# A change to a kernel

A Trainium2 kernel in raw Bass. Each change is traced through the code before it is run; then its result is given, and at the end why.

## The inputs

From the reference program:

~~~python
kernel_name = 'mk_metaformer_d2_conv_nhwc1024_r4_06e03b'
~~~

The reference program's inputs, by name, type and shape:

~~~text
x: float32 [16, 16, 16, 256]
L0_conv_t: float32 [16]
L0_conv_weights1: float32 [16, 16, 16, 2]
L0_conv_ke_weights: float32 [4, 8, 32]
L0_conv_ke_bias: float32 [1, 1, 32]
L0_ffn_router_w: float32 [8, 256]
L0_ffn_gate_w: float32 [8, 512, 256]
L0_ffn_up_w: float32 [8, 512, 256]
L0_ffn_down_w: float32 [8, 256, 512]
L1_conv_entry_w: float32 [3, 3, 256, 128]
L1_conv_entry_s: float32 [128]
L1_conv_entry_b: float32 [128]
L1_conv_vqk_w: float32 [128, 16]
L1_conv_vqk_s: float32 [16]
L1_conv_vqk_b: float32 [16]
L1_conv_hqk_w: float32 [128, 16]
L1_conv_hqk_s: float32 [16]
L1_conv_hqk_b: float32 [16]
L1_conv_val_w: float32 [128, 128]
L1_conv_val_s: float32 [128]
L1_conv_val_b: float32 [128]
L1_conv_vca_w0: float32 [128, 32]
L1_conv_vca_wh: float32 [4, 32, 32]
L1_conv_vca_we: float32 [32, 128]
L1_conv_hca_w0: float32 [128, 32]
L1_conv_hca_wh: float32 [4, 32, 32]
L1_conv_hca_we: float32 [32, 128]
L1_conv_end_w: float32 [128, 128]
L1_conv_end_s: float32 [128]
L1_conv_end_b: float32 [128]
L1_conv_il_w: float32 [256, 128]
L1_conv_il_s: float32 [128]
L1_conv_il_b: float32 [128]
L1_ffn_w_router: float32 [8, 256]
L1_ffn_w1_stack: float32 [8, 256, 256]
L1_ffn_w2_stack: float32 [8, 256, 256]
L1_ffn_ws1: float32 [512, 256]
L1_ffn_ws2: float32 [256, 512]
~~~

## The kernel

This version passes the check below. Parts that the changes do not touch are left out, as marked.

~~~python
from contextlib import ExitStack
import numpy as np
import concourse.bass as bass
from concourse import mybir
ALU = mybir.AluOpType
ACT = mybir.ActivationFunctionType
AX_X = mybir.AxisListType.X
F32 = mybir.dt.float32
I32 = mybir.dt.int32
HALF = mybir.dt.float32r
P = 128
IMAGES, ROWS, COLS, C = 16, 16, 16, 256
TOKENS = IMAGES * ROWS * COLS
TILES = TOKENS // P
KC = C // P
HALVES = TILES // IMAGES
ROWS_T = ROWS // HALVES
MODES = 16
E = 8
ROUTE_M = 32
I0, I1, IS = 512, 256, 512
SPLIT_K = 2
F = 128
# ... lines 24 to 31 left out
CHUNKS, CHUNK_T = 4, 8
RING = 2
# ... lines 34 to 36 left out
def constants():
# ... lines 38 to 46 left out
    parts["ident"] = np.eye(P)
# ... lines 48 to 58 left out
    parts["freq"] = np.pad(freq[:, None], ((0, P - 2 * MODES), (0, 0)))
    parts["phase"] = np.pad(np.where(j >= MODES, np.pi / 2, 0.0)[:, None], ((0, P - 2 * MODES), (0, 0)))
    head = (np.arange(COLS)[None, :] % 4 == j[:, None] // 8)
    parts["head"] = np.pad(head, ((0, P - 2 * MODES), (0, 0)))
    for name, group in (("same_col", np.arange(P) % 8), ("same_row", np.arange(P) // COLS)):
# ... lines 64 to 66 left out
        parts[name + "_l"] = np.pad(left, ((0, P - 9), (0, 0)))
        parts[name + "_r"] = np.pad(right, ((0, P - 9), (0, 0)))
    arrays, where = {}, {}
    for name, a in parts.items():
        a = np.asarray(a, np.float32)
        kind = "konst_mix" if name in ("dft", "idft", "freq", "phase", "head", "row_of") else "konst_attn" if name[:5] == "same_" else "konst"
        at = sum(other.shape[1] for other in arrays.get(kind, []))
        where[name] = (kind, at, a.shape[1])
# ... lines 75 to 83 left out
def build(nc, A, out):
    _, where = constants()
    ctx = ExitStack()
    with ctx:
# ... lines 88 to 95 left out
        def sb(name, shape, dt=F32, on=ctx, side=None):
            return on.enter_context(nc.sbuf_tensor(name, shape, dt, side=side))
        def pb(name, width, on=ctx):
            return on.enter_context(nc.psum_tensor(name, [P, width], F32))
        konst = {}
        def place_tables(kind, on=ctx):
            konst[kind] = sb(f"{kind}_sb", [P, sum(w for k, _, w in where.values() if k == kind)], on=on)
        place_tables("konst")
        def K(name, parts=P):
            kind, at, w = where[name]
            return konst[kind][0:parts, at:at + w]
        x_life = ExitStack()
        x_res = sb("x_res", [P, TILES * C], on=x_life, side="right")
        x_dram = nc.dram_tensor("x_rows", (P, TILES * C), F32, kind="Internal").ap()
        h_dram = nc.dram_tensor("h_rows", (TOKENS, C), F32, kind="Internal").ap()
# ... lines 111 to 117 stand in the diff
        twice_mean = sb("twice_mean", [P, CHUNK_T])
        var_eps = sb("var_eps", [P, CHUNK_T])
        sqrt_v = sb("sqrt_v", [P, CHUNK_T])
# ... lines 121 to 123 left out
        choices = sb("choices", [P, HALVES * P])
        w_top = choices[:, 0:2 * TILES]
        pos_i = choices[:, 2 * TILES:4 * TILES].bitcast(I32)
        ids_i = choices[:, 4 * TILES:4 * TILES + TABLE_T].bitcast(I32)
        experts_i = sb("experts_i", [1, WORDS], I32)
        moe0, moe0_right = ExitStack(), ExitStack()
        with ExitStack() as raw:
            gate0_raw, up0_raw = (sb(f"{name}0_raw", [P, E * KC * I0], on=raw) for name in ("gate", "up"))
        gate0_low, up0_low = (sb(f"{name}0_low", [P, E * KC * I0], HALF, on=moe0) for name in ("gate", "up"))
        loads = {n: nc.alloc_semaphore(name=f"loaded_{n}") for n in ("konst_mix", "konst", *(f"x{c}" for c in range(CHUNKS)), *(f"xt{c}" for c in range(CHUNKS)), "spectral", "router0", "gate0_0", "gate0_1", "up0", "down0", "down0_plain", "router1", "conv", "attn")}
        def x_tile(j, width=C, n=1):
# ... lines 135 to 143 left out
        class Halves:
# ... lines 145 to 148 left out
            def share(self, n):
                left = len(self.pieces) - self.first
                each = -(-left // (IMAGES - 1))
# ... lines 152 to 160 left out
            def high(self, act, n):
# ... lines 162 to 165 left out
                nc.scalar.activation(self.pieces[n][1], self.whole(n), ACT.Copy).then_inc(self.high_done, 1)
            def low(self, dve, n):
                dve.wait_ge(self.high_done, n + 1)
                low_half(nc.vector, self.pieces[n][2], self.whole(n), self.pieces[n][1]).then_inc(self.low_done, 1)
# ... lines 170 to 175 stand in the diff
            def __init__(self, tag, on):
                self.work, *self.one_hot = [sb(f"{tag}_{n}", [P, TILES * E], on=on) for n in ("work", "one_hot0", "one_hot1")]
                self.top = [sb(f"{tag}_top{k}", [P, TILES], on=on) for k in range(2)]
                self.row = sb(f"{tag}_row", [P, TILES], on=on)
            def select(self, chain, n, logits):
                part = PARTS[n]
                tiles = slice(*part)
# ... lines 183 to 189 stand in the diff
                    chain(nc.vector.tensor_tensor(by_token(work, part), of, over_e(top[k]), ALU.is_equal))
                    chain(nc.vector.tensor_tensor(by_token(work, part), by_token(work, part), over_j(K("first_wins"), part), ALU.mult))
                    chain(nc.vector.reduce_max(row[:, tiles], by_token(work, part), AX_X))
                    chain(nc.vector.tensor_tensor(by_token(one_hot[k], part), by_token(work, part), over_e(row), ALU.is_equal))
                    if k == 0:
                        chain(nc.vector.scalar_tensor_tensor(out=by_token(masked, part), in0=by_token(one_hot[0], part), scalar=-BIG,
                                                             in1=logits, op0=ALU.mult, op1=ALU.add))
        def router_front(tag, choice, w_router, load, halves, logits_ps, first):
            with ExitStack() as on:
                s = {n: sem(f"{tag}_{n}") for n in ("var", "sqrt", "rstd", "xn_dve", "xn_act", "transposed", "copied", "routed", "logits_sb", "logits", "chain", "spilled")}
# ... lines 200 to 207 stand in the diff
                def _(sp):
                    rows = h_dram.rearrange("(j p) c -> p j c", p=P)
                    first(sp)
                    for n in range(IMAGES):
# ... lines 212 to 217 left out
                    sp.wait_ge(s["spilled"], IMAGES * 16)
                    for b in range(RING):
                        sp.wait_ge(s_stored[b], IMAGES // RING * 16)
                @block.scalar
                def _(act):
# ... lines 223 to 232 left out
                                             scale=rstds[:, t:t + 1]).then_inc(s["xn_act"], 1)
                    def copy(n):
                        act.wait_ge(s["transposed"], n + 1)
# ... lines 236 to 248 stand in the diff
                    for n in range(IMAGES):
# ... lines 250 to 261 stand in the diff
                        pe.wait_ge(s["xn_dve"], n + 1)
                        pe.wait_ge(s["xn_act"], n + 1)
                        if n >= RING:
                            pe.wait_ge(s["copied"], n - RING + 1)
                        for kc in range(KC):
                            for h in range(HALVES):
                                last = nc.tensor.transpose(bankT[n % RING][:, (kc * HALVES + h) * P:(kc * HALVES + h + 1) * P],
                                                           xn[n % RING][:, h * C + kc * P:h * C + (kc + 1) * P], K("ident"))
# ... lines 270 to 298 stand in the diff
                    st = stats[:, :].rearrange("p (t f) -> p t f", f=6)
                    def variances(c):
                        for t in range(CHUNK_T):
                            last = nc.vector.bn_stats(stats[:, 6 * t:6 * t + 6], x_tile(c * CHUNK_T + t))
# ... lines 303 to 311 left out
                    def deviations(c):
                        tiles = slice(c * CHUNK_T, (c + 1) * CHUNK_T)
# ... lines 314 to 318 left out
                        chain(nc.vector.tensor_tensor(rstds[:, tiles], rstd[:, :], newton[:, :], ALU.mult))
                        nc.vector.tensor_tensor(shift[:, tiles], twice_mean[:, :], rstds[:, tiles], ALU.mult).then_inc(s["rstd"], 1)
# ... lines 321 to 331 left out
                    for n in range(IMAGES):
                        if n + 1 < IMAGES and (n + 1) % 4:
# ... lines 334 to 336 left out
                        if n % 4 == 0 and n // 4 + 1 < CHUNKS:
                            variances(n // 4 + 1)
                        if n % 4 == 2 and n // 4 + 1 < CHUNKS:
# ... lines 340 to 347 stand in the diff
                s = {n: sem(f"{tag}_{n}") for n in ("tail_chain", "apart", "exp", "totals", "bases", "words", "packed", "filled")}
                s_equal, s_one_hot, s_spread = ([sem(f"{tag}_{n}{k}") for k in range(2)] for n in ("equal", "one_hot", "spread"))
                one_hot, top, row = choice.one_hot, choice.top, choice.row
                sums_ps = pb(f"{tag}_sums", 512, on=tail)
                ids_ps = pb(f"{tag}_ids", TABLE_T, on=tail)
                words_ps = pb(f"{tag}_words", 512, on=tail)
# ... lines 354 to 365 left out
                def tokens(t, at, width):
                    return t[:, at:at + BATCH].unsqueeze(2).broadcast_to([P, BATCH, width])
# ... lines 368 to 374 left out
                def _(act):
                    act.wait_ge(s["apart"], 1)
                    nc.scalar.activation(share[:, :], apart[:, :], ACT.Exp).then_inc(s["exp"], 1)
                    for n in range(TILES // BATCH):
                        for k in range(2):
                            act.wait_ge(s_equal[k], n + 1)
                            for i in range(BATCH):
                                part = at_tile[k][n % RING][:, i * TABLE_T:(i + 1) * TABLE_T]
                                last = nc.scalar.activation(part, part.bitcast(F32), ACT.Copy, scale=token[:, n * BATCH + i:n * BATCH + i + 1])
                            last.then_inc(s_one_hot[k], 1)
                @block.tensor
                def _(pe):
                    pe.wait_ge(s["totals"], 1)
                    totals = count[:, :].rearrange("p (e j) -> p e j", e=E)[:, :, TILES - 1]
                    nc.tensor.matmul(sums_ps[:, 0:E], K("before"), totals, start=True, stop=True)
                    nc.tensor.matmul(sums_ps[:, E:2 * E], K("ones"), totals, start=True, stop=True).then_inc(s["bases"], 1)
                    nc.tensor.matmul(ids_ps[:, :], K("ident"), zeros[:, :], start=True, stop=False)
# ... lines 392 to 398 left out
                    nc.tensor.matmul(ids_ps[:, :], K("ident"), zeros[:, :], start=False, stop=True).then_inc(s["filled"], 1)
                    pe.wait_ge(s["words"], 1)
                    nc.tensor.matmul(words_ps[0:1, 0:WORDS], etile[:, :], K("words"), start=True, stop=True).then_inc(s["packed"], 1)
                @block.vector
                def _(dve):
                    chain = Chain(dve, s["tail_chain"])
                    choice.select(chain, 1, logits)
                    nc.vector.memset(zeros[:, :], 0.0)
                    chain(nc.vector.tensor_tensor(by_token(chosen), by_token(one_hot[0]), by_token(one_hot[1]), ALU.add))
                    for e in range(E):
                        last = nc.vector.tensor_tensor_scan(count[:, e * TILES:(e + 1) * TILES], zeros[:, 0:TILES],
                                                            by_token(chosen)[:, :, e], 0.0, ALU.add, ALU.add)
                    last.then_inc(s["totals"], 1)
                    nc.vector.tensor_tensor(apart[:, :], top[1][:, :], top[0][:, :], ALU.subtract).then_inc(s["apart"], 1)
                    nc.vector.tensor_scalar(token[:, :], K("tile_base"), K("column"), None, ALU.add)
# ... lines 414 to 421 left out
                    chain(nc.vector.tensor_tensor(by_token(chosen), count[:, :].rearrange("p (e j) -> p j e", e=E),
                                                  over_j(offset[:, :]), ALU.add))
                    for k in range(2):
                        chain(nc.vector.tensor_tensor(one_hot[k][:, :], one_hot[k][:, :], chosen[:, :], ALU.mult))
                        chain(nc.vector.reduce_sum(pos[:, k * TILES:(k + 1) * TILES], by_token(one_hot[k]), AX_X))
# ... lines 427 to 431 left out
                    for n in range(TILES // BATCH):
                        for k in range(2):
# ... lines 434 to 436 left out
                            nc.vector.tensor_tensor(table(at_tile[k][n % RING]), K("ramp")[:, 0:TABLE_T].unsqueeze(1).broadcast_to([P, BATCH, TABLE_T]),
                                                    tokens(slot_tile, at_j, TABLE_T), ALU.is_equal)
                            nc.vector.tensor_tensor(table(at_row[k][n % RING]), K("ramp").unsqueeze(1).broadcast_to([P, BATCH, P]),
# ... lines 440 to 445 left out
                    chain(nc.vector.tensor_scalar(past[:, :], ends[:, :], K("column"), None, ALU.is_le))
# ... lines 447 to 452 left out
        def mlp(tag, n_tiles, hidden, up, down, gate=None, load=(), experts=True, sink=None, plain=None, follow=None):
            KI = hidden // P
            DEPTH = ROUND_T
            on = ExitStack()
            with on:
# ... lines 458 to 463 left out
                def operand(name, width, w):
                    dt = F32 if len(w) == 1 else HALF
                    return [[sb(f"{tag}_{name}{b}_{part}", [P, width], dt, on=on) for part in range(len(w))] for b in range(RING)]
                rows = [sb(f"{tag}_rows_sb{g}", [P, C], on=on) for g in range(DEPTH)]
                DEPTH_R = 2 * DEPTH
                routed = [sb(f"{tag}_routed_sb{g}", [P, C], on=on) for g in range(DEPTH_R)] if not experts else None
# ... lines 470 to 474 left out
                bankH = pb(f"{tag}_bankH", 512, on=on)
                bankA = pb(f"{tag}_bankA", 512, on=on)
                bankG = [pb(f"{tag}_bankG{b}", 512, on=on) for b in range(RING)]
                bankU = [pb(f"{tag}_bankU{b}", 512, on=on) for b in range(RING)] if gate is not None else bankG
                bankY = [pb(f"{tag}_bankY{b}", 512, on=on) for b in range(RING)]
# ... lines 480 to 488 left out
                def _(pool):
# ... lines 490 to 495 left out
                    else:
                        for j in range(n_tiles):
                            for k in range(2):
# ... lines 499 to 501 left out
                                nc.gpsimd.indirect_dma_start(
                                    routed[u % DEPTH_R][:, :], None, y_dram,
# ... lines 504 to 541 left out
                def _(pe):
# ... lines 543 to 547 left out
                    def turn_h(t, i):
                        pe.wait_ge(s_rows[i % DEPTH], (t - i) * (16 // DEPTH) + (i // DEPTH + 1) * 16)
                        pe.wait_ge(s["h_copied"], t + 1)
                        for kc in range(KC):
                            last = nc.tensor.transpose(bankH[:, kc * P:(kc + 1) * P], rows[i % DEPTH][:, kc * P:(kc + 1) * P], K("ident"))
                        last.then_inc(s["h_turned"], 1)
                    def turn_a(t, i):
                        pe.wait_ge(s["a"], t + 1 + RING)
                        pe.wait_ge(s["a_copied"], t + 1)
                        for k in range(KI):
                            last = nc.tensor.transpose(bankA[:, k * P:(k + 1) * P], a_sb[i % RING][:, k * P:(k + 1) * P], K("ident"))
# ... lines 559 to 608 left out
                def _(act):
                    act.sem_inc(s["h_copied"], 1)
                    act.sem_inc(s["y_copied"], RING)
                    def copy_h(t, i):
                        act.wait_ge(s["h_turned"], t + 1)
                        act.wait_ge(s["up"], t + 1)
                        nc.scalar.activation(hT[i % RING][0][:, :], bankH[:, 0:C], ACT.Copy) \
# ... lines 616 to 624 left out
                    def copy_a(t, i):
# ... lines 626 to 629 left out
                        nc.scalar.activation(aT[i % RING][0][:, :], bankA[:, 0:KS * P], ACT.Copy).then_inc(s["a_high"], 1)
                    def copy_y(t, i):
                        act.wait_ge(s["down"], t + 1 + RING)
                        act.wait_ge(s_stored[i % RING], (t - i) * (16 // RING) + i // RING * 16 + 16)
                        nc.scalar.activation(y_sb[i % RING][:, :], bankY[i % RING][:, 0:C], ACT.Copy).then_inc(s["y_copied"], 1)
# ... lines 635 to 707 left out
        class SharedLead:
            GROUP = 4
            GROUPS = TILES // GROUP
            KI = IS // P
            N = GROUP * P
# ... lines 713 to 720 left out
            def load(self, sp, g):
# ... lines 722 to 725 left out
                width = KC * self.N
                sp.dma_start(self.hT_raw[g % RING][:, :], ht_dram[:, g * width:(g + 1) * width]).then_inc(self.s_raw[g % RING], 16)
            def high_h(self, act, g):
# ... lines 729 to 733 left out
                nc.scalar.activation(self.hT[g % RING][0][:, :], self.hT_raw[g % RING][:, :], ACT.Copy).then_inc(self.s["h_high"], 1)
# ... lines 735 to 750 left out
        def shared(lead, ws2):
            GROUP, GROUPS, KI, N = lead.GROUP, lead.GROUPS, lead.KI, lead.N
            LEAD = KI + 2
            DEPTH = 8
            AHEAD_Y = DEPTH // 2
            with ExitStack() as on:
                s = dict(lead.s, **{n: sem(f"shared_{n}") for n in ("square", "a_high", "a_low", "down", "sum", "added", "stored")})
                s_routed = [sem(f"shared_routed{g}") for g in range(DEPTH)]
                routed = [sb(f"shared_y{g}", [P, C], on=on) for g in range(DEPTH)]
# ... lines 760 to 786 left out
                def _(pe):
                    def project_back(t):
# ... lines 789 to 792 left out
                        for k in range(KI):
                            at = k * N + t % GROUP * P
# ... lines 795 to 803 left out
                def _(act):
                    def activate(c):
# ... lines 806 to 815 left out
                        nc.scalar.activation(aT[g % RING][0][:, k * N:(k + 1) * N], a[k][:, :], ACT.Copy).then_inc(s["a_high"], 1)
# ... lines 817 to 856 left out
        def attention(on):
            PAIRS = IMAGES // 2
            PT = 2 * HALVES
            BATCH = IMAGES // 2
            GATE = 5
            W2 = COLS + 2
            IMG = (ROWS + 2) * W2
# ... lines 864 to 870 left out
            s.update({f"f_{n}": sem(f"moe1_{n}") for n in ("var", "log", "root", "xn", "turned", "copied", "logits", "logits_t", "turned_back", "kept")})
# ... lines 872 to 893 left out
            xT = sb("moe1_xT", [P, KC * 512], on=on)
            logits_t = sb("moe1_logits_t", [P, P], on=on)
# ... lines 896 to 956 left out
            def image(part, kc, n):
                at = (n // 2 % RING * KC + kc) * 2 * IMG + n % 2 * IMG
# ... lines 959 to 964 left out
            def _(sp):
# ... lines 966 to 976 left out
                for i in range(0, PAIRS + DRAIN):
# ... lines 978 to 991 left out
                    if has(i - 5):
                        width = KC * 512
                        sp.wait_ge(s["f_copied"], 2 * (i - 5) + 2)
                        sp.dma_start(ht_dram[:, (i - 5) * width:(i - 4) * width], xT[:, :]).then_inc(s_turned_out, 16)
# ... lines 996 to 1000 left out
                for b in range(RING):
                    sp.wait_ge(s_stored[b], IMAGES // RING * 16)
# ... lines 1003 to 1014 left out
            def _(pe):
                def turn(p, n):
# ... lines 1017 to 1023 left out
                    for kc in range(KC):
                        for h in range(HALVES):
                            at = (n * HALVES + h) * C + kc * P
                            last = nc.tensor.transpose(bankT[:, (kc * HALVES + h) * P:(kc * HALVES + h + 1) * P], xn_p[:, at:at + P], K("ident"))
                    last.then_inc(s["turned"], 1)
                def convolve(p, first, end):
# ... lines 1030 to 1036 left out
                    for step in range(first, end):
# ... lines 1038 to 1041 left out
                        at = ((dr * 3 + dc) * KC + kc) * F
# ... lines 1043 to 1081 left out
                        last = nc.tensor.transpose(bankP[ax][:, t * P:(t + 1) * P], expo[ax][:, t * P:(t + 1) * P], K("ident"))
# ... lines 1083 to 1121 left out
                        last = nc.tensor.transpose(bankX[:, t * P:(t + 1) * P], gated[:, t * P:(t + 1) * P], K("ident"))
# ... lines 1123 to 1131 left out
                def branch(i):
# ... lines 1133 to 1139 left out
                    for kc in range(KC):
                        at = kc * IMAGES + b * BATCH
                        last = nc.tensor.matmul(dst, pooled[:, at:at + BATCH], il_w[:, kc * F:(kc + 1) * F], start=False, stop=(kc == KC - 1))
                    last.then_inc(s["branch"], 1)
                def turn_rows(p, n):
# ... lines 1145 to 1148 left out
                    pe.wait_ge(s["lows"], min(2 * (p + 5) + 2, IMAGES))
# ... lines 1150 to 1168 left out
                def turn_logits(p):
                    if not has(p):
                        return
                    pe.wait_ge(s["f_logits_t"], p + 1)
                    nc.tensor.transpose(bankX[:, 0:P], logits_t[:, :], K("ident")).then_inc(s["f_turned_back"], 1)
# ... lines 1174 to 1226 left out
            def _(act):
                def normalise(p, tiles=WHOLE):
                    if not has(p):
                        return
                    act.wait_ge(s["rstd"], batch(p, tiles) + 1)
# ... lines 1232 to 1237 left out
                def roots(p, f, tiles=WHOLE):
                    cols = slice(tiles[0], tiles[-1] + 1)
                    if has(p):
                        act.wait_ge(s["var"], batch(p, tiles) + 1)
# ... lines 1242 to 1245 left out
                    if has(p):
                        act.wait_ge(s["log"], batch(p, tiles) + 1)
# ... lines 1248 to 1271 left out
                def copy_rows(p, n):
# ... lines 1273 to 1278 left out
                    nc.scalar.activation(xT[:, :].rearrange("p (k x) -> p k x", k=KC)[:, :, n * 256:(n + 1) * 256],
                                         bankT[:, :].rearrange("p (k x) -> p k x", k=KC), ACT.Copy).then_inc(s["f_copied"], 1)
                def copy_logits(p):
                    if not has(p):
                        return
                    act.wait_ge(s["f_logits"], p + 1)
                    nc.scalar.activation(logits_t[:, :], bankX[:, 0:P], ACT.Copy).then_inc(s["f_logits_t"], 1)
# ... lines 1286 to 1317 left out
                def copy_along(p):
# ... lines 1319 to 1323 left out
                    nc.scalar.activation(att_along[p % RING][:, :], bankP["along"][:, :], ACT.Copy).then_inc(s["along_sb"], 1)
                def copy_gated(p):
# ... lines 1326 to 1328 left out
                    nc.scalar.activation(val2[:, :], bankX[:, :], ACT.Copy).then_inc(s["gated_sb"], 1)
                def copy_feat2(p):
# ... lines 1331 to 1335 left out
                    nc.scalar.activation(feat2[:, :], bankX[:, :], ACT.Copy).then_inc(s["feat2"], 1)
                nc.scalar.preload_act_table_set("natural_log_exp_and_others")
                act.wait_ge(loads["conv"], 16)
                for n in range(W_PARTS):
                    nc.scalar.activation(w_half[0][:, w_part(n)], w_raw[:, w_part(n)], ACT.Copy).then_inc(s["w_high"], 1)
# ... lines 1341 to 1347 left out
                for i in range(0, PAIRS + DRAIN):
# ... lines 1349 to 1360 left out
                    copy_logits(i - 5)
# ... lines 1362 to 1372 left out
            def _(dve):
                chain = Chain(dve, s["chain"])
                def add_routed(p, k, tiles):
# ... lines 1376 to 1379 left out
                    for t in tiles:
# ... lines 1381 to 1386 left out
                def statistics(p, tiles=WHOLE):
                    if not has(p):
                        return
                    cols = slice(tiles[0], tiles[-1] + 1)
                    dve.wait_ge(s["sum"], place(p, 1, tiles[-1]) + 1)
                    for t in tiles:
# ... lines 1393 to 1403 left out
                def deviations(p, tiles=WHOLE):
                    if not has(p):
                        return
                    cols = slice(tiles[0], tiles[-1] + 1)
                    if p:
                        dve.wait_ge(s["xn"], p + 1)
                    dve.wait_ge(s["root"], batch(p, tiles) + 1)
# ... lines 1411 to 1555 left out
                def keep_logits(p):
# ... lines 1557 to 1559 left out
                    last = nc.vector.tensor_copy(logits1[:, p * PT * E:(p + 1) * PT * E].rearrange("p (t e) -> p t e", e=E),
                                                 bankX[:, 0:P].rearrange("p (t m) -> p t m", m=ROUTE_M)[:, :, 0:E])
                    last.then_inc(s["f_kept"], 1)
                def tables():
                    dve.wait_ge(loads["attn"], ATTN_LOADS * 16)
                    for ax in AXES:
                        for side in range(2):
                            last = nc.vector.tensor_copy(mask[ax][side][:, :], K(f"{table[ax]}_{'lr'[side]}", 9))
# ... lines 1568 to 1573 left out
                    nc.vector.tensor_copy(ones2[:, :], K("ones", 2))
                    chain(nc.vector.tensor_copy(bias_part[0][:, :], bias_raw[:, :]))
                    chain(low_half(nc.vector, bias_part[1][:, :], bias_raw[:, :], bias_part[0][:, :]))
                    chain(nc.vector.tensor_scalar(bias_raw[:, :], bias_part[0][:, :].bitcast(F32), K("ident", 2)[:, 0:1], None, ALU.mult))
                    nc.vector.scalar_tensor_tensor(out=bias_rows[:, :], in0=bias_part[1][:, :].bitcast(F32), scalar=K("ident", 2)[:, 1:2], in1=bias_raw[:, :],
# ... lines 1579 to 1613 left out
                JOINS = {(4, 0): (0,), (4, 1): (1, 2), (5, 1): (3,), (8, 0): (4,), (8, 1): (5,), (9, 1): (6, 7)}
                for i in range(0, PAIRS + DRAIN):
                    sum_rows(i - 2)
# ... lines 1617 to 1623 stand in the diff
                        join(p)
                    row_stats(i - 4, 0)
                    add_routed(i + 2, 0, range(PT // 2, PT))
# ... lines 1627 to 1663 left out
        with ExitStack() as on:
            HALF_T = TILES // 2
            HALF_B = IMAGES // 2
# ... lines 1667 to 1672 left out
            with ExitStack() as held:
                xT = sb("mix_xT", [P, KC * TOKENS], on=held)
# ... lines 1675 to 1697 left out
            gate0_high, up0_high = (sb(f"{name}0_high", [P, E * KC * I0], HALF, on=moe0) for name in ("gate", "up"))
            step = 1024
            weight_pieces = [((loads[where], 16), high[:, at:at + step], low[:, at:at + step], raw_w[:, at:at + step])
                             for name, high, low, raw_w in (("gate0", gate0_high, gate0_low, gate0_raw), ("up0", up0_high, up0_low, up0_raw))
                             for at in range(0, E * KC * I0, step)
                             for where in ([f"gate0_{at // (E * KC * I0 // 2)}"] if name == "gate0" else ["up0"])]
            halves0 = Halves("w0", weight_pieces, first=GATE_PIECES)
            bankT = [pb(f"mix_bankT{b}", 512, on=on) for b in range(RING)]
            spec_ps = pb("mix_spec", TILES * 2 * MODES, on=on)
            mix_ps = pb("mix_mix", MODES * 2 * TILES, on=on)
            small_ps = pb("mix_small", 512, on=on)
# ... lines 1709 to 1716 left out
            def _(sp):
                sp.dma_start(spectral[:, :], A["spectral"]).then_inc(loads["spectral"], 16)
                tokens = TOKENS // CHUNKS
                for c in range(CHUNKS):
                    sp.dma_start(xT[:, :].rearrange("p (k t) -> p k t", k=KC)[:, :, c * tokens:(c + 1) * tokens],
                                 A["xt"].rearrange("p (k t) -> p k t", k=KC)[:, :, c * tokens:(c + 1) * tokens]).then_inc(loads[f"xt{c}"], 16)
                    sp.dma_start(x_tile(c * CHUNK_T, n=CHUNK_T), A["x"][:, c * CHUNK_T * C:(c + 1) * CHUNK_T * C]).then_inc(loads[f"x{c}"], 16)
                sp.dma_start(router0[:, :], A["L0_ffn_router_w"]).then_inc(loads["router0"], 16)
# ... lines 1725 to 1730 left out
            def _(act):
                for kind in ("konst_mix", "konst"):
                    act.dma_start(konst[kind][:, :], A[kind]).then_inc(loads[kind], 16)
                def block_diagonal(r, w3, rows=range(ROWS_T)):
                    for t in rows:
                        last = nc.scalar.activation(bd[r][:, :].rearrange("p (m t o) -> p m t o", t=ROWS_T, o=COLS)[:, :, t, :], w3, ACT.Copy,
                                                    scale=K("row_of")[:, t:t + 1])
                    if rows[-1] == ROWS_T - 1:
                        last.then_inc(s["block_diag"], 1)
                def copy_columns(o):
# ... lines 1741 to 1743 left out
                    nc.scalar.activation(columns[o % RING][:, :], bankT[o % RING][0:2 * MODES, :], ACT.Copy).then_inc(s["columns"], 1)
# ... lines 1745 to 1776 left out
                for g in range(2):
                    act.wait_ge(s["turned"], g + 1)
                    nc.scalar.activation(turned[0][:, g * 512:(g + 1) * 512], bankT[g][:, :], ACT.Copy).then_inc(s["turned_high"], 1)
            @block.vector
            def _(dve):
# ... lines 1782 to 1784 left out
                so5 = spec[:, :].rearrange("p (m v b h) -> p v b h m", v=3, b=IMAGES, h=HALVES)
# ... lines 1786 to 1788 left out
                def gather_stats(c):
                    dve.wait_ge(loads[f"x{c}"], 16)
                    for t in range(CHUNK_T):
                        at = 6 * (c % 2 * CHUNK_T + t)
                        last = nc.vector.bn_stats(stats_h[:, at:at + 6], x_tile(c * CHUNK_T + t))
                    return last
                def variances(half, last):
                    tiles = slice(half * HALF_T, (half + 1) * HALF_T)
# ... lines 1797 to 1800 left out
                    nc.vector.tensor_scalar(means[:, tiles], twice_h[:, :], 0.5, None, ALU.mult)
# ... lines 1802 to 1805 left out
                def deviations(half):
                    tiles = slice(half * HALF_T, (half + 1) * HALF_T)
# ... lines 1808 to 1812 left out
                    chain(nc.vector.tensor_tensor(rstds[:, tiles], rstd_h[:, :], newton_h[:, :], ALU.mult))
                def normalise(half):
                    tiles = slice(half * HALF_T, (half + 1) * HALF_T)
                    dve.wait_ge(s["dft"], (half + 1) * (BLOCKS // 2))
                    nc.vector.scalar_tensor_tensor(out=dc_h[:, :], in0=means[:, tiles], scalar=-float(C), in1=ps_tile[:, tiles, 0],
                                                   op0=ALU.mult, op1=ALU.add)
                    chain(nc.vector.tensor_tensor(by_tile[:, tiles, :], ps_tile[:, tiles, :],
                                                  rstds[:, tiles].unsqueeze(2).broadcast_to([P, HALF_T, 2 * MODES]), ALU.mult))
                    chain(nc.vector.tensor_tensor(by_tile[:, tiles, 0], dc_h[:, :], rstds[:, tiles], ALU.mult))
                def spectrum(half, m0, m1):
# ... lines 1823 to 1828 left out
                    for n, (r, w) in enumerate(((0, 0), (1, 1), (0, 1), (1, 0))):
# ... lines 1830 to 1837 left out
                freq, phase = K("freq", 2 * MODES), K("phase", 2 * MODES)
# ... lines 1839 to 1856 left out
                nc.vector.tensor_tensor(emb_x[:, :].rearrange("j (t i) -> j t i", i=COLS),
                                        emb[:, :].unsqueeze(2).broadcast_to([2 * MODES, ROWS, COLS]),
                                        K("head", 2 * MODES).unsqueeze(1).broadcast_to([2 * MODES, ROWS, COLS]),
# ... lines 1860 to 1875 left out
                chain(nc.vector.tensor_copy(idft[0][:, :], K("idft")))
                low_half(nc.vector, idft[1][:, :], K("idft"), idft[0][:, :])
# ... lines 1878 to 1892 left out
                mp = mix_ps[:, :].rearrange("p (m r b h) -> p r b h m", r=2, b=IMAGES, h=HALVES)
                sc = scaled[:, :].rearrange("p (b h r m) -> p r b h m", h=HALVES, r=2, m=MODES)
                for g in range(2):
# ... lines 1896 to 1899 left out
                    for r in range(2):
                        nc.vector.tensor_tensor(sc[:, r, :, :, modes], mp[:, r, :, :, modes],
                                                rn[:, :, modes].unsqueeze(1).broadcast_to([P, IMAGES, HALVES, GROUP_M]),
# ... lines 1903 to 1907 left out
                for n in range(IMAGES):
# ... lines 1909 to 1913 left out
            def _(pe):
                dft = K("dft").rearrange("p (k f) -> p k f", k=KC)
                def transform(o):
# ... lines 1917 to 1920 left out
                    for kc in range(KC):
                        last = nc.tensor.matmul(bankT[o % RING][0:2 * MODES, :], dft[:, kc, :], xT[:, kc * TOKENS + o * 512:kc * TOKENS + (o + 1) * 512],
                                                start=(kc == 0), stop=(kc == KC - 1))
                    last.then_inc(s["rows"], 1)
                def turn_columns(o):
                    pe.wait_ge(s["columns"], o + 1)
                    for t in range(4):
                        j = o * 4 + t
                        last = nc.tensor.transpose(spec_ps[:, j * 32:(j + 1) * 32], columns[o % RING][:, t * P:(t + 1) * P], K("ident", 2 * MODES)[:, 0:2 * MODES])
# ... lines 1930 to 1958 left out
                for g in range(8):
                    last = nc.tensor.transpose(bankT[g // 4][:, g % 4 * P:(g % 4 + 1) * P], scaled[:, g * P:(g + 1) * P],
                                               K("ident"))
                    if g % 4 == 3:
                        last.then_inc(s["turned"], 1)
                for n in range(IMAGES):
# ... lines 1965 to 1974 left out
        down0_high = sb("down0_high", [P, E * SPLIT_K * C], HALF, on=moe0)
        with ExitStack() as raw:
            down0_raw = sb("down0_raw", [P, E * SPLIT_K * C], on=raw)
        down0_low = sb("down0_low", [P, E * SPLIT_K * C], HALF, on=moe0)
# ... lines 1979 to 1986 left out
        def load_plain(sp):
            for k in range(SPLIT_K, I0 // P):
                sp.dma_start(down0_plain[k - SPLIT_K][:, :].rearrange("p (e c) -> p e c", e=E), by_expert[:, :, k, :]).then_inc(loads["down0_plain"], 16)
        weight_pieces.extend(((loads["down0"], 16), down0_high[:, at:at + step], down0_low[:, at:at + step], down0_raw[:, at:at + step])
# ... lines 1991 to 2000 stand in the diff
        moe0.close()
        clear_semaphores()
        x_res = sb("x_res1", [P, TILES * C], side="right")
# ... lines 2004 to 2013 left out
        router1 = sb("router1_sb", [P, KC * ROUTE_M])
# ... lines 2015 to 2023 left out
        routing = ExitStack()
        choice = Choice("moe1", routing)
        logits1 = sb("moe1_logits", [P, TILES * E], on=routing)
        def halves_of(name, width):
            return [sb(f"{name}_{n}", [P, width], HALF, side="right") for n in range(2)]
        up1 = halves_of("up1", E * KC * I1)
        down1, ws1, ws2 = [], [], []
        with ExitStack() as on:
# ... lines 2032 to 2038 stand in the diff
            shared(lead, ws2)
def padded_pair(v, h, axis):
    pad = [(0, 0), (0, 0)]
    pad[axis] = (0, 32 - G)
    return np.ascontiguousarray(np.concatenate([np.pad(v, pad), np.pad(h, pad)], axis))
def block_diagonal(v, h):
    return np.ascontiguousarray(np.concatenate([np.concatenate([v, np.zeros_like(v)], 1), np.concatenate([np.zeros_like(h), h], 1)], 0))
def by_contracted_row(w):
    e, o, c = w.shape
    return np.ascontiguousarray(w.reshape(e, o, c // P, P).transpose(3, 0, 2, 1).reshape(P, -1))
def layouts(inputs):
    a = {k: np.asarray(v) for k, v in inputs.items()}
    t = np.ascontiguousarray
    return {
# ... lines 2053 to 2069 left out
        "out_rows": t(np.concatenate([a[f"L1_conv_{n}"] for n in ("end_s", "il_s", "val_s", "end_b", "il_b", "val_b")])[None]),
        "L1_ffn_w_router": by_contracted_row(np.pad(a["L1_ffn_w_router"], ((0, ROUTE_M - E), (0, 0)))[None]),
        "L1_ffn_ws1": by_contracted_row(a["L1_ffn_ws1"][None]),
# ... lines 2073 to 2079 stand in the diff
    }
def kernel(**inputs):
    import concourse.bacc as bacc
# ... lines 2083 to 2089 left out
    return r.results[0]["out"].reshape(IMAGES, ROWS, COLS, C)
~~~

## The check

Each version is built for the chip and then run in the instruction-level simulator with its race detector on. The run must end, and the outputs must be finite and agree with the reference within bounds. A version can fail by a data race, a semaphore race, a deadlock, NaN or inf, wrong values, a read of memory that it has not written, or a refusal by the build. The simulator fills memory that was never written with NaN and refuses most reads of bytes that still belong to an earlier tile.

## Change 1, to the kernel above

~~~diff
--- before.py
+++ after.py
@@ -111,7 +111,7 @@
         branch_dram = nc.dram_tensor("branch_rows", (IMAGES, F), F32, kind="Internal").ap()
         ht_dram = nc.dram_tensor("h_turned", (P, KC * TOKENS), F32, kind="Internal").ap()
         y_dram = nc.dram_tensor("y_rows", (SLOT_TILES * P, C), F32, kind="Internal").ap()
-        router0 = sb("router0_sb", [P, KC * E])
+        router0 = sb("router0_sb", [P, KC * ROUTE_M])
         stats = sb("stats", [P, CHUNK_T * 6])
         means = sb("means", [P, TILES])
         rstds = sb("rstds", [P, TILES])
@@ -170,6 +170,8 @@
         PARTS = ((0, 3 * TILES // 4), (3 * TILES // 4, TILES))
         def by_token(t, part=(0, TILES)):
             return t[:, part[0] * E:part[1] * E].rearrange("p (j e) -> p j e", e=E)
+        def by_pair(t, tiles):
+            return t[:, 0:tiles * ROUTE_M].rearrange("p (j m) -> p j m", m=ROUTE_M)[:, :, 0:E]
         def over_j(t, part=(0, TILES)):
             return t.unsqueeze(1).broadcast_to([P, part[1] - part[0], E])
         class Choice:
@@ -183,7 +185,6 @@
                 work, one_hot, masked, top, row = self.work, self.one_hot, self.one_hot[1], self.top, self.row
                 def over_e(t):
                     return t[:, tiles].unsqueeze(2).broadcast_to([P, part[1] - part[0], E])
-                logits = logits.rearrange("p (j e) -> p j e", e=E)
                 for k in range(2):
                     of = logits if k == 0 else by_token(masked, part)
                     chain(nc.vector.reduce_max(top[k][:, tiles], of, AX_X))
@@ -200,8 +201,8 @@
                 s_stored = [sem(f"{tag}_stored{b}") for b in range(RING)]
                 xT = [sb(f"{tag}_xT{b}", [P, KC * HALVES * P], on=on) for b in range(RING)]
                 bankT = [pb(f"{tag}_bankT{b}", 512, on=on) for b in range(RING)]
-                bankL = [pb(f"{tag}_bankL{b}", HALVES * P, on=on) for b in range(RING)]
-                logits_t = choices[0:E, :]
+                bankL = [pb(f"{tag}_bankL{b}", 512, on=on) for b in range(RING)]
+                logits_t = [choices[:, b * P:(b + 1) * P] for b in range(RING)]
                 shift = sb(f"{tag}_shift", [P, TILES], on=on)
                 block = on.enter_context(nc.Block())
                 @block.sync
@@ -236,13 +237,11 @@
                         if n >= RING:
                             act.wait_ge(s["routed"], n - RING + 1)
                         nc.scalar.activation(xT[n % RING][:, :], bankT[n % RING][:, :], ACT.Copy).then_inc(s["copied"], 1)
-                    def copy_logits(n):
-                        if n < 0:
-                            return
-                        act.wait_ge(s["routed"], n + 1)
-                        if n:
-                            act.wait_ge(s["logits"], n)
-                        nc.scalar.activation(logits_t, bankL[n % RING][0:E, :], ACT.Copy).then_inc(s["logits_sb"], 1)
+                    def copy_logits(q):
+                        act.wait_ge(s["routed"], 2 * q + 2)
+                        if q >= RING:
+                            act.wait_ge(s["logits"], q - RING + 1)
+                        nc.scalar.activation(logits_t[q % RING], bankL[q % RING][:, 0:P], ACT.Copy).then_inc(s["logits_sb"], 1)
                     root(0)
                     normalise(0)
                     normalise(1)
@@ -250,12 +249,13 @@
                         for piece in halves.share(n):
                             halves.high(act, piece)
                         copy(n)
-                        copy_logits(n - 1)
+                        if n % 2 == 0 and n:
+                            copy_logits(n // 2 - 1)
                         if n + RING < IMAGES:
                             normalise(n + RING)
                         if n % 4 == 1 and n // 4 + 1 < CHUNKS:
                             root(n // 4 + 1)
-                    copy_logits(IMAGES - 1)
+                    copy_logits(IMAGES // 2 - 1)
                 @block.tensor
                 def _(pe):
                     def transpose(n):
@@ -270,29 +270,28 @@
                         last.then_inc(s["transposed"], 1)
                     def route(n):
                         pe.wait_ge(s["copied"], n + 1)
-                        if n >= RING:
-                            pe.wait_ge(s["logits_sb"], n - RING + 1)
+                        q = n // 2
+                        if n % 2 == 0 and q >= RING:
+                            pe.wait_ge(s["logits_sb"], q - RING + 1)
                         for kc in range(KC):
-                            last = nc.tensor.matmul(bankL[n % RING][0:E, :], w_router[:, kc * E:(kc + 1) * E],
-                                                    xT[n % RING][:, kc * HALVES * P:(kc + 1) * HALVES * P], start=(kc == 0), stop=(kc == KC - 1))
+                            for h in range(HALVES):
+                                at = (n % 2 * HALVES + h) * ROUTE_M
+                                last = nc.tensor.matmul(bankL[q % RING][at:at + ROUTE_M, 0:P], w_router[:, kc * ROUTE_M:(kc + 1) * ROUTE_M],
+                                                        xT[n % RING][:, (kc * HALVES + h) * P:(kc * HALVES + h + 1) * P], start=(kc == 0), stop=(kc == KC - 1))
                         last.then_inc(s["routed"], 1)
-                    def turn_logits(n):
-                        if n < 0:
-                            return
-                        pe.wait_ge(s["logits_sb"], n + 1)
-                        for h in range(HALVES):
-                            t = n * HALVES + h
-                            at = t % PARTS[0][1] * E
-                            last = nc.tensor.transpose(logits_ps[t // PARTS[0][1]][:, at:at + E], logits_t[:, h * P:(h + 1) * P], K("ident", E)[:, 0:E])
-                        last.then_inc(s["logits"], 1)
+                    def turn_logits(q):
+                        pe.wait_ge(s["logits_sb"], q + 1)
+                        at = q * 2 * HALVES % PARTS[0][1] * ROUTE_M
+                        nc.tensor.transpose(logits_ps[q * 2 * HALVES // PARTS[0][1]][:, at:at + P], logits_t[q % RING], K("ident")).then_inc(s["logits"], 1)
                     pe.wait_ge(loads[load], 16)
                     transpose(0)
                     for n in range(IMAGES):
                         if n + 1 < IMAGES:
                             transpose(n + 1)
                         route(n)
-                        turn_logits(n - 1)
-                    turn_logits(IMAGES - 1)
+                        if n % 2 == 1 and n > 1:
+                            turn_logits(n // 2 - 1)
+                    turn_logits(IMAGES // 2 - 1)
                 @block.vector
                 def _(dve):
                     chain = Chain(dve, s["chain"])
@@ -340,8 +339,8 @@
                             deviations(n // 4 + 1)
                         if n % 4 == 3 and n + 1 < IMAGES:
                             normalise(n + 1)
-                    dve.wait_ge(s["logits"], PARTS[0][1] // HALVES)
-                    choice.select(chain, 0, logits_ps[0][:, 0:PARTS[0][1] * E])
+                    dve.wait_ge(s["logits"], PARTS[0][1] // (2 * HALVES))
+                    choice.select(chain, 0, by_pair(logits_ps[0], PARTS[0][1]))
         def router_tail(tag, choice, logits, late=None):
             BATCH = 4
             with ExitStack() as tail:
@@ -1617,7 +1616,7 @@
                     sum_columns(i - 3)
                     add(i - 4)
                     if i == PAIRS + DRAIN - 1:
-                        choice.select(chain, 0, logits1[:, 0:PARTS[0][1] * E])
+                        choice.select(chain, 0, by_token(logits1, PARTS[0]))
                     add_routed(i + 2, 0, range(0, PT // 2))
                     leaky(i - 2, 0)
                     for p in JOINS.get((i, 0), ()):
@@ -1991,10 +1990,10 @@
                              for at in range(0, E * SPLIT_K * C, step))
         with ExitStack() as routing:
             choice = Choice("moe0", routing)
-            logits_ps = [pb(f"moe0_logits{n}", 512, on=routing) for n in range(2)]
+            logits_ps = [pb(f"moe0_logits{n}", width, on=routing) for n, width in enumerate((1024, 512))]
             router_front("moe0", choice, router0, "router0", halves0, logits_ps, load_down)
             end_x_life()
-            router_tail("moe0", choice, logits_ps[1][:, 0:(TILES - PARTS[0][1]) * E], load_plain)
+            router_tail("moe0", choice, by_pair(logits_ps[1], TILES - PARTS[0][1]), load_plain)
         mlp("experts0", SLOT_TILES, I0, [up0_high, up0_low], [down0_high, down0_low], [gate0_high, gate0_low],
             (("down0_plain", (I0 // P - SPLIT_K) * 16),), plain=down0_plain)
         moe0_right.close()
@@ -2032,7 +2031,7 @@
             attention(on)
         clear_semaphores()
         with routing:
-            router_tail("moe1", choice, logits1[:, PARTS[1][0] * E:PARTS[1][1] * E])
+            router_tail("moe1", choice, by_token(logits1, PARTS[1]))
         with ExitStack() as held:
             lead = SharedLead(ws1, held)
             mlp("experts1", SLOT_TILES, I1, up1, down1, follow=lead)
@@ -2073,7 +2072,7 @@
         "L1_ffn_ws2": by_contracted_row(a["L1_ffn_ws2"][None]),
         "L1_ffn_w1_stack": by_contracted_row(a["L1_ffn_w1_stack"]),
         "L1_ffn_w2_stack": by_contracted_row(a["L1_ffn_w2_stack"]),
-        "L0_ffn_router_w": by_contracted_row(a["L0_ffn_router_w"][None]),
+        "L0_ffn_router_w": by_contracted_row(np.pad(a["L0_ffn_router_w"], ((0, ROUTE_M - E), (0, 0)))[None]),
         "L0_ffn_gate_w": by_contracted_row(a["L0_ffn_gate_w"]),
         "L0_ffn_up_w": by_contracted_row(a["L0_ffn_up_w"]),
         "L0_ffn_down_w": by_contracted_row(a["L0_ffn_down_w"]),
~~~

### Trace

1. Hunks in order.
   - `router0` grows from [128,16] to [128,64].
   - `by_pair` is new: a view with 32 columns per tile, keeping the first 8.
   - `select` no longer rearranges `logits`.
   - `bankL` goes from 256 to 512 columns. `logits_t` becomes two [128,128] slices of `choices`.
   - Act's `copy_logits(q)` now works per pair of images, and its calls move.
   - PE's `route` writes 32-partition strips. `turn_logits(q)` does one 128x128 transpose.
   - DVE waits for `logits` at 24//4 = 6 and passes `by_pair`.
   - The attention select and both tails pass 3-D views.
   - `logits_ps` widths become 1024 and 512.
   - The layout pads the L0 router to 32 rows.

2. Constants: TOKENS = 4096, TILES = 32, HALVES = 2, KC = 2, PARTS = (0,24),(24,32). `choices` is [128,256], so slices 0:128 and 128:256 fit. Its other views (`w_top`, `pos_i`, `ids_i`) are results of the routing. The old `logits_t` already used `choices[0:E, :]`, all 256 columns; the new one adds partitions 8 to 127. The printed front lines put nothing else in `choices`, and `select` writes only work, one_hot, top and row.

3. Weights. The padded array is (32,256); with [None], `by_contracted_row` reshapes to (1,32,2,128), transposes to (128,1,2,32), and gives (128,64). `router0[:, kc*32:(kc+1)*32]` is therefore chunk kc with experts in columns 0..7 and zeros after. The DMA writes `router0[:, :]` whole, so no column is unwritten. The line creating the DRAM tensors is left out. SBUF growth is 192 bytes per partition; the total cannot be formed.

4. PSUM in the front: `logits_ps` 2 + 1 banks, `bankT` 2, `bankL` 2, that is 7 of 8. The mix banks were opened on an `on` stack that has ended. In the tail, 3 banks of logits plus `sums`, `ids` and `words` come to 6 as printed. Every front width is a multiple of 512, so tensors stay bank-aligned if the first one is.

5. `route`. Image 0: `at` = 0 and 32. Image 1: 64 and 96. Image 2: q = 1, other bank, 0 and 32. Each output is 32 partitions by 128 columns, inside one bank. Could `start` at h = 1 wipe h = 0's partial sum, since kc is the outer loop and both groups are open? The Trainium skill's PSUM page gives the zero region as the bank times the 32-partition quadrants written; h = 0 and h = 1 are in different quadrants, so kc = 1 adds to each correctly. Image 1's starts touch quadrants 2 and 3, so image 0's finished sums survive.

6. Is an output starting at partition 96 legal? The TensorE page of the Trainium skill lists output starts 0/32/64/96 as column tiles, and M = 32 fits. K is 128 in every one, so there is a single row tile, and the row-tile collision in one bank does not arise. One increment on the last matmul covers the others because matmuls complete in program order.

7. Layout of the transpose. `bankL[q%2]` partition 32*(2*(n%2)+h)+m holds logit m of tile 2n+h = 4q+2*(n%2)+h. Transposed, columns 32*i+m belong to tile 4q+i. `at` is evaluated left to right: q = 0 gives 0, q = 4 gives 16*32 = 512 (the start of the second bank), q = 5 gives 640 to 768. q = 6 gives 24//24 = 1, at 0; q = 7 gives at 128. None crosses a bank. `by_pair` reads j*32+e over 768 and 256 columns, both fully written. The [128,128] input and `K("ident")` agree in shape, and the output is fp32.

8. Calls. Act: n = 2 copies q = 0, n = 4 q = 1, ..., n = 14 q = 6, then q = 7 after the loop. PE: n = 3 turns q = 0, ..., n = 15 turns q = 6, then q = 7. Eight of each, in order. The `n > 1` guard skips n = 1, which would give q = -1.

9. Deadlock? Act at n = 2 needs `routed` 2, from route(1). Before that PE runs transpose(2), needing `xn_act` 3, from normalise(2), issued in act's n = 0, and route(1) needs `copied` 2 from act's n = 1. Closed. PE at n = 4 needs `logits_sb` 1, which act posts at n = 2. Middle trip q = 3: act at n = 8 needs `routed` 8 and `logits` 2, the latter from turn_logits(1) at PE n = 5. PE at n = 9 turns q = 3, needing `logits_sb` 4 from act n = 8. Last: act's q = 7 needs `routed` 16 and `logits` 6 (PE n = 13); PE's last turn needs `logits_sb` 8. No cycle. Some DVE waits are left out, but the xn/transposed/copied protocol is not changed in the diff.

10. Reuse of `bankL`: route(4) rewrites bank 0 after `logits_sb` 1, the completion of copy q = 0. Does route(5), which has no such wait, stay safe? It follows route(4) on PE, and PE's sequencer has passed that wait; act's next read of this bank waits `routed` 6. During act's read of q, PE can write only q+1's bank, because q+2 waits. Bank conflict closed by `pe.wait_ge(s["logits_sb"], q - RING + 1)`.

11. Reuse of `logits_t`: copy q = 2 waits `logits` 1, the end of the transpose reading slot 0. Reuse of `xT`: act's copy(n) still waits `routed` n-1, and `routed` still counts images. The old wait on `logits` n guarded a single buffer; two buffers with a lag of two replace it.

12. DVE waits `logits` 6: q = 0..5, exactly tiles 0..23 in the two banks of `logits_ps[0]`. Turns 6 and 7 write `logits_ps[1]`, a third bank, and act reads `bankL`. So DVE's read meets no other engine in its banks. One read spans two banks, which the Trainium skill's errata page allows on TRN2. Each DVE instruction has one PSUM tensor input: `of` against `top`, and `in1=logits` against `one_hot[0]` in SBUF.

13. Shapes in `select`: `by_pair` gives [128,24,8], equal to `by_token(work, part)`; the tail gives [128,8,8]. For moe1, `by_token(logits1, PARTS[0])` is columns 0:192 and PARTS[1] is 192:256, the ranges the old slices had. All four select inputs are 3-D now. Whether unprinted tail lines use `logits` otherwise is not shown.

14. No fault was found. The riskiest new access is act's full-partition read of `bankL` beside PE's strip writes; `act.wait_ge(s["routed"], 2 * q + 2)` and the `logits_sb` wait close it. What remains is unseen space and builder checks, both small. The forecast is a pass.

Verdict before the run: it passes the check (chance of passing: 88 in 100).

### Result

The version passed the check.

## Why change 1 passed

A near version failed with a data race:

~~~text
PsumBankConflict: PSUM bank conflict (core 0): PE WRITE(moe0_logits) and the earlier DVE READ(moe0_logits) both use PSUM bank 1, partitions 0-31, and nothing orders them: the earlier instruction is DVE instruction #251 and engine PE is only synchronized with DVE instructions through #249.
Prior Instruction I-1301 : DVE TensorTensor wait:S[moe0_chain]>=33 out=[dt.float32@moe0_work_set:[[256, 128], [1, 192]]] in=[dt.float32@moe0_logits_set:[[1024, 128], [32, 24], [1, 8]], dt.float32@moe0_top0_set:[[32, 128], [1, 24], [0, 8]]] op=AluOpType.is_equal  update:S[moe0_chain]++1
[cut]
~~~

From that version to this one (the hunks that bear on the fault; 2 others are left out):

~~~diff
--- before.py
+++ after.py
@@ -171,6 +171,6 @@
         def by_token(t, part=(0, TILES)):
             return t[:, part[0] * E:part[1] * E].rearrange("p (j e) -> p j e", e=E)
-        def by_pair(t, part):
-            return t[:, part[0] * ROUTE_M:part[1] * ROUTE_M].rearrange("p (j m) -> p j m", m=ROUTE_M)[:, :, 0:E]
+        def by_pair(t, tiles):
+            return t[:, 0:tiles * ROUTE_M].rearrange("p (j m) -> p j m", m=ROUTE_M)[:, :, 0:E]
         def over_j(t, part=(0, TILES)):
             return t.unsqueeze(1).broadcast_to([P, part[1] - part[0], E])
@@ -277,10 +277,11 @@
                             for h in range(HALVES):
                                 at = (n % 2 * HALVES + h) * ROUTE_M
-                                last = nc.tensor.matmul(bankL[q % RING][at:at + ROUTE_M, :], w_router[:, kc * ROUTE_M:(kc + 1) * ROUTE_M],
+                                last = nc.tensor.matmul(bankL[q % RING][at:at + ROUTE_M, 0:P], w_router[:, kc * ROUTE_M:(kc + 1) * ROUTE_M],
                                                         xT[n % RING][:, (kc * HALVES + h) * P:(kc * HALVES + h + 1) * P], start=(kc == 0), stop=(kc == KC - 1))
                         last.then_inc(s["routed"], 1)
                     def turn_logits(q):
                         pe.wait_ge(s["logits_sb"], q + 1)
-                        nc.tensor.transpose(logits_ps[:, q * P:(q + 1) * P], logits_t[q % RING], K("ident")).then_inc(s["logits"], 1)
+                        at = q * 2 * HALVES % PARTS[0][1] * ROUTE_M
+                        nc.tensor.transpose(logits_ps[q * 2 * HALVES // PARTS[0][1]][:, at:at + P], logits_t[q % RING], K("ident")).then_inc(s["logits"], 1)
                     pe.wait_ge(loads[load], 16)
                     transpose(0)
@@ -340,5 +341,5 @@
                             normalise(n + 1)
                     dve.wait_ge(s["logits"], PARTS[0][1] // (2 * HALVES))
-                    choice.select(chain, 0, by_pair(logits_ps, PARTS[0]))
+                    choice.select(chain, 0, by_pair(logits_ps[0], PARTS[0][1]))
         def router_tail(tag, choice, logits, late=None):
             BATCH = 4
@@ -1990,8 +1991,8 @@
         with ExitStack() as routing:
             choice = Choice("moe0", routing)
-            logits_ps = pb("moe0_logits", TILES * ROUTE_M, on=routing)
+            logits_ps = [pb(f"moe0_logits{n}", width, on=routing) for n, width in enumerate((1024, 512))]
             router_front("moe0", choice, router0, "router0", halves0, logits_ps, load_down)
             end_x_life()
-            router_tail("moe0", choice, by_pair(logits_ps, PARTS[1]), load_plain)
+            router_tail("moe0", choice, by_pair(logits_ps[1], TILES - PARTS[0][1]), load_plain)
         mlp("experts0", SLOT_TILES, I0, [up0_high, up0_low], [down0_high, down0_low], [gate0_high, gate0_low],
             (("down0_plain", (I0 // P - SPLIT_K) * 16),), plain=down0_plain)
~~~

The easiest place to break is DVE's first select beside PE's last turns. DVE waits only for `PARTS[0][1] // (2 * HALVES)` = 6 turns, then reads tiles 0 to 23. Turns 6 and 7 may still be running.

The near version kept all 32 tiles in one 1024-column tensor, 512 columns per bank. Turn q wrote `logits_ps[:, q * P:(q + 1) * P]`, so turns 6 and 7 wrote columns 768 to 1023. DVE's read of tiles 16 to 23 covers columns 512 to 767 of that same second bank. The message names the DVE `is_equal` read `[32, 24], [1, 8]` and a PE write of `moe0_logits` in bank 1. The PE instruction is not named; it is likely turn 6 or 7.

The deciding rule is the PSUM page's: engines conflict by bank and 32-partition quadrant, even at disjoint columns. The message itself names only the bank and partitions 0-31.

Here `enumerate((1024, 512))` allocates two tensors. Index `q * 2 * HALVES // PARTS[0][1]` is 0 for q = 0 to 5 and 1 for q = 6 and 7. The late turns write at 0 and 128 of `logits_ps[1]`, in another bank. The six awaited turns are all the writers of the two banks that DVE reads.

On a chip. No chip run of this version is shown, and a pass in the simulator leaves that open.

The trace in hindsight. The forecast was right. Step 12 decided it: six turns cover tiles 0 to 23, and turns 6 and 7 write "a third bank". Step 7 supplies the correct offsets: 512 for q = 4, 640 for q = 5, then 0 and 128 in the second tensor. Step 14 named act's read of `bankL` as the riskiest access, while the near run failed at the logits banks. The pass settles the doubts of steps 3, 4, 9 and 13 about space, DVE waits left out and unprinted tail lines, for the build and simulator only.

To carry over. When results of one PE stream are consumed in parts, map every write still allowed after the consumer's wait to its PSUM bank and quadrant, and check that none falls in a bank being read, even at other columns.
